# A change to a kernel

A Trainium2 kernel in Tile for eight cores. Each change is traced through the code before it is run; then its result is given, and at the end why.

## The inputs

From the reference program:

~~~python
kernel_name = 'mk_adj_resnorm_d4_adj_r2_c8e243'
~~~

The reference program's inputs, by name, type and shape, before any split over the cores:

~~~text
x: bfloat16 [4096, 64]
adj: bfloat16 [4096, 4096]
L0_gnn_W: bfloat16 [64, 64]
L0_gnn_b: bfloat16 [64]
L1_gnn_W: bfloat16 [64, 128]
L2_gnn_W: bfloat16 [64, 64]
L2_gnn_Theta: bfloat16 [64, 64]
L2_gnn_Wq: bfloat16 [64, 64]
L2_gnn_bq: bfloat16 [64]
L2_gnn_Wv: bfloat16 [64, 64]
L2_gnn_bv: bfloat16 [64]
L3_gnn_weight: bfloat16 [64, 64]
L3_gnn_bias: bfloat16 [64]
~~~

## The kernel

This version passes the check below. Parts that the changes do not touch are left out, as marked.

~~~python
import math
import concourse.bass as bass
from concourse import mybir
from concourse.masks import make_identity
F32 = mybir.dt.float32
BF = mybir.dt.bfloat16
Alu = mybir.AluOpType
Act = mybir.ActivationFunctionType
AX = mybir.AxisListType.X
GROUPS = [list(range(8))]
I16 = mybir.dt.int16
ENG = mybir.EngineType
STEP = 128.0
W_SCALE = 2.0**27
def input_shard_spec():
    return {}
def kernel(tc, ins, outs):
# ... lines 18 to 20 left out
    V, S, G, PE, SY = nc.vector, nc.scalar, nc.gpsimd, nc.tensor, nc.sync
# ... lines 22 to 25 left out
    with contextlib.ExitStack() as st:
        pool = st.enter_context(tc.sbuf_pool(name="sb", bufs=1))
        sm = st.enter_context(tc.sbuf_pool(name="sm", bufs=1))
        pbig = st.enter_context(tc.psum_pool(name="pbig", bufs=2))
        ptr = st.enter_context(tc.psum_pool(name="ptr", bufs=2))
        pmm = st.enter_context(tc.psum_pool(name="pmm", bufs=1))
        psm = st.enter_context(tc.psum_pool(name="psm", bufs=1))
        st.enter_context(tc.manual_schedule(engines={ENG.PE, ENG.DVE, ENG.Activation}))
        def gather(dst, src, pattern="R p f -> S p R f"):
            with tc.collective(replica_groups=GROUPS, shared_outs=[dst], sems=1) as cc:
                (recv,) = cc.sems
                kw = {"rearrange": pattern} if " S" in pattern.split("->")[0] else {"repeat": pattern}
                inc = cc.remote_dma_broadcast_einops(dst, src, remote_sem=recv, **kw)
                cc.wait_inc(recv, inc, acquire=[dst])
# ... lines 40 to 47 left out
        def load_A(t):
            for h in range(2):
                SY.dma_start(
# ... lines 51 to 55 left out
        SY.dma_start(out=xown[:], in_=x[bass.ds(row0, 512), :].rearrange("(t p) f -> p t f", p=128))
        def load(name, shape, src):
            w = pool.tile(shape, BF, name="w_" + name)
            SY.dma_start(out=w[:], in_=src)
            return w
        b0 = load("b0", [128, 64], ins["L0_gnn_b"][:].unsqueeze(0).to_broadcast([128, 64]))
# ... lines 62 to 67 stand in the diff
        def load_B(q):
            SY.dma_start(
                out=B[:, 4 * q : 4 * q + 4, :],
                in_=adj[q * 512 : (q + 1) * 512, bass.ds(row0, 512)].rearrange("(T p) c -> p T c", p=128),
            )
        for q in range(3):
            load_B(q)
# ... lines 75 to 84 stand in the diff
        identf = pool.tile([128, 128], F32, name="identf")
        make_identity(nc, identf[:])
        ones = pool.tile([128, 128], BF, name="ones")
# ... lines 88 to 98 stand in the diff
        V.scalar_tensor_tensor(out=tri[:], in0=ident[:], scalar=100 * STEP, in1=tri[:], op0=Alu.mult, op1=Alu.add)
        uwin = pool.tile([128, 64], BF, name="uwin")
        G.memset(uwin[:, 0:32], 1.0)
        G.memset(uwin[:, 32:64], 0.0)
        xaug = pool.tile([128, 32, 65], BF, name="xaug", tag="asb")
        G.memset(xaug[:, :, 64:65], 1.0)
        AT = pool.tile([128, 32, 512], BF, name="AT")
        HT = pool.tile([128, 32, 512], BF, name="HT")
        p0 = pmm.tile([128, 4, 65], F32, name="p0", tag="mm")
        def flip0(n):
            t, g = n // 4, n % 4
            wide = n % 2 == 0
            tp = (pbig if wide else ptr).tile([128, 8, 128], BF, name="tpw" if wide else "tp", tag="big" if wide else "tr")
            for k in range(8):
                T = g * 8 + k
                PE.transpose(tp[:, k, :], A[t][:, T * 128 : (T + 1) * 128], ident[:])
            dst = AT[:, g * 8 : g * 8 + 8, t * 128 : (t + 1) * 128]
            if n % 5 in (1, 3) and n < 15:
                S.activation(dst, tp[:], Act.Copy)
            else:
                V.tensor_copy(dst, tp[:])
        def agg0(n):
            t, g = n // 4, n % 4
            for T in range(8 * g, 8 * g + 8):
                PE.matmul(p0[:, t, :], lhsT=AT[:, T, t * 128 : (t + 1) * 128], rhs=xaug[:, T, :], start=(T == 0), stop=(T == 31))
        def xT_of(g):
            pt = ptr.tile([128, 8, 128], BF, name="pt", tag="tr")
            for k in range(8):
                T = 16 * g + 2 * k
# ... lines 128 to 131 left out
        def h0_of(g, xT0):
# ... lines 133 to 136 left out
            for a in range(2):
# ... lines 138 to 140 left out
                else:
                    S.activation(dst, ph[:, a * 8 : a * 8 + 8, :], Act.Copy)
        xTs = [xT_of(0), xT_of(1)]
        flip0(0)
        h0_of(0, xTs[0])
        flip0(1)
# ... lines 147 to 202 stand in the diff
                PE.transpose(p[:, t, :], xt[:, t, :], ident[:])
            xT = pool.tile([65, 512], BF, name="xT", tag="rowb")
# ... lines 205 to 231 stand in the diff
            V.tensor_scalar(AT[:, 4 * q : 4 * q + 4, :], AT[:, 4 * q : 4 * q + 4, :], 0.0, None, op0=Alu.not_equal)
        cnt = {}
        def w_count(t):
            if t == 0:
                cnt["p"] = psm.tile([128, 4, 32], F32, name="pcn", tag="sm")
            for T in range(32):
                PE.matmul(cnt["p"][:, t, :], lhsT=AT[:, T, t * 128 : (t + 1) * 128], rhs=uwin[:, 32 - T : 64 - T], start=(T == 0), stop=(T == 31))
            if t == 3:
                cnt["n"] = sm.tile([128, 4, 32], BF, name="cn", tag="xnd")
                S.activation(cnt["n"][:], cnt["p"][:], Act.Copy, scale=-STEP)
        def w_carry():
            pcr = ptr.tile([32, 4, 128], BF, name="pcr", tag="tr")
            for t in range(4):
                PE.transpose(pcr[:, t, :], cnt["n"][:, t, :], ident[:])
            S.activation(car[:].rearrange("a (t i) -> a t i", t=4), pcr[:], Act.Copy)
        w_done = [0]
        def w_fill(n, on_dve=False):
            for T in range(w_done[0], min(w_done[0] + n, 32)):
# ... lines 250 to 256 stand in the diff
            w_done[0] = min(w_done[0] + n, 32)
        Hp = [pool.tile([128, 4096], BF, name=f"Hp{t}") for t in range(4)]
        thv = []
# ... lines 260 to 294 stand in the diff
            V.tensor_scalar(ss[:], ss[:], 1e-16, None, op0=Alu.max)
            S.activation(ss[:], ss[:], Act.Ln)
            nrm = pool.tile([128, 4], F32, name="nrm", tag="nrm")
            S.activation(nrm[:], ss[:], Act.Exp, scale=0.5)
# ... lines 299 to 332 stand in the diff
            xnd = sm.tile([128, 4, 2, 64], BF, name="xnd", tag="xnd")
            for h in range(2):
# ... lines 335 to 341 stand in the diff
            xng = pool.tile([128, 8, 256], BF, name="xng", tag="xng")
            gather(xng[:], xns[:])
            pxf = psm.tile([64, 4, 128], F32, name="pxf", tag="sm")
            for t in range(4):
                PE.transpose(pxf[:, t, :], x[:, t, :], identf[:])
            xTf = sm.tile([64, 512], F32, name="xTf", tag="rowf")
            S.activation(xTf[:], pxf[:].rearrange("f t i -> f (t i)"), Act.Copy)
            q2 = psm.tile([128, 4, 128], F32, name="q2", tag="sm")
            for t in range(4):
# ... lines 351 to 357 stand in the diff
            V.tensor_scalar(asend[:, 32:36], asend[:, 32:36], 1e-16, None, op0=Alu.max)
# ... lines 359 to 365 stand in the diff
                f = sm.tile([128, 4], F32, name="f", tag="f", bufs=2)
                S.activation(f[:], mx[:], Act.Exp, bias=nm[:])
                return nm, f
            def row_sum(f, es):
                fs = sm.tile([128, 4], F32, name="fs", tag="fs", bufs=2)
                tot = sm.tile([128, 1], F32, name="tot", tag="tot", bufs=2)
                V.tensor_tensor_reduce(out=fs[:], in0=f[:], in1=es[:], op0=Alu.mult, op1=Alu.add, scale=1.0, scalar=0.0, accum_out=tot[:])
                return tot
            def chunks(lhs, rhs, place, out_exp, hooks, neg):
# ... lines 375 to 384 left out
                for n in range(16):
# ... lines 386 to 393 left out
                    V.tensor_tensor_reduce(out=hc, in0=pbv, in1=place(A[t][:], c), op0=Alu.mult, op1=Alu.max, scale=1.0, scalar=-3.0e38, accum_out=mx[:, c : c + 1])
                    neg(n, nx[:, c : c + 1], mx[:, c : c + 1])
                    hooks(n, t, c, mx, es, ess, True)
                    S.activation(out_exp(hc), hc, Act.Exp, bias=nx[:, c : c + 1], accum_out=es[:, c : c + 1])
# ... lines 398 to 402 left out
            if it == 0:
                for t in range(4):
                    later.append(lambda t=t: w_count(t))
# ... lines 406 to 412 stand in the diff
                tot = row_sum(rm[t][1], es)
                wb = sm.tile([128, 4], BF, name="wb", tag="wb", bufs=2)
                V.reciprocal(tot[:], tot[:])
                V.tensor_scalar(wb[:], rm[t][1][:], tot[:], None, op0=Alu.mult)
                column_sums(t, wb)
            def att_neg(n, o, i):
                (V if n >= 12 else G).tensor_scalar(o, i, -1.0, None, op0=Alu.mult)
            def att_hooks(n, t=0, c=0, mx=None, es=None, ess=None, early=False):
                if early or n < 0:
# ... lines 422 to 427 stand in the diff
                if c == 1 and t:
# ... lines 429 to 444 stand in the diff
            V.tensor_copy(asend[:, 0:32], pc[:])
            ag = pool.tile([128, 8, 36], F32, name="ag", tag="ag")
            gather(ag[:], asend[:])
            w_fill(1)
# ... lines 449 to 470 stand in the diff
                    for i in range(4):
                        r, a = 2 * q + i // 2, i % 2
                        for h in range(2):
                            T = 4 * r + 2 * h + a
                            PE.matmul(prs[q][64 * h : 64 * h + 64, i, :], lhsT=ident[0:32, T : T + 1].to_broadcast([32, 64]), rhs=cmT[:], start=True, stop=True)
                else:
                    V.tensor_tensor(out=xng[:, 2 * q : 2 * q + 2, :], in0=xng[:, 2 * q : 2 * q + 2, :], in1=prs[q][:].rearrange("p (r a) i -> p r (a i)", a=2), op=Alu.mult)
            prs = {}
            for q in (0, 1):
                mask_cols(q, 0)
                mask_cols(q, 1)
# ... lines 482 to 488 stand in the diff
                    T = g * 8 + k
                    PE.transpose(tp[:, k, :], Hp[t][:, T * 128 : (T + 1) * 128], ident[:])
                dst = HT[:, g * 8 : g * 8 + 8, t * 128 : (t + 1) * 128]
                if t >= 2 and g % 2:
                    V.tensor_copy(dst, tp[:])
                else:
                    S.activation(dst, tp[:], Act.Copy)
            def transposed(t):
                for g in range(4):
                    flip(t, g)
# ... lines 499 to 562 left out
            w_fill(3)
# ... lines 564 to 566 left out
            w_fill(2)
# ... lines 568 to 570 left out
            V.tensor_tensor(out=conn[:, 2:3], in0=conn[:, 2:3], in1=conn2[:], op=Alu.add)
            zs = sm.tile([128, 4], F32, name="zs", tag="zs")
            V.tensor_tensor(out=zs[:], in0=conn[:], in1=nrm[:], op=Alu.mult)
# ... lines 574 to 604 stand in the diff
                    for u in range(2):
                        T = 4 * r + 2 * k + u
                        for t in range(4):
                            PE.matmul(pa[:, r, u, :], lhsT=Hp[t][:, T * 128 : (T + 1) * 128], rhs=Tn[:, t, :], start=(t == 0), stop=(t == 3))
                S.activation(asb[:, k, 0:4, :, 0:64], pa[:, 0:4, :, :], Act.Copy)
                V.tensor_copy(asb[:, k, 4:8, :, 0:64], pa[:, 4:8, :, :])
                gather(ar[:, k, :, :], asb[:, k, :, :, :].rearrange("p r u f -> p r (u f)"), "R p S f -> S p R f")
            def edge_total(k):
                pr2 = psm.tile([128, 2, 65], F32, name="pr2", tag="sm")
                for r in range(8):
                    PE.matmul(pr2[:].rearrange("p u f -> p (u f)"), lhsT=ident[:], rhs=ar[:, k, r, :], start=(r == 0), stop=(r == 7))
# ... lines 616 to 668 stand in the diff
~~~

## The check

Each version is built for the chip and then run in the instruction-level simulator with its race detector on. The run must end, and the outputs must be finite and agree with the reference within bounds. A version can fail by a data race, a semaphore race, a deadlock, NaN or inf, wrong values, a read of memory that it has not written, or a refusal by the build. The simulator fills memory that was never written with NaN and refuses most reads of bytes that still belong to an earlier tile. Tile gives a tile its slot at its first write; tiles of one tag take their slots in the order in which the code first writes them, while other ready work may be reordered; a deadlock over slots is found when the kernel is built.

## Change 1, to the kernel above

~~~diff
--- before.py
+++ after.py
@@ -62,6 +62,8 @@
         W1 = load("W1", [64, 128], ins["L1_gnn_W"][:, :])
         W2 = load("W2", [64, 64], ins["L2_gnn_W"][:, :])
         Th = load("Th", [64, 64], ins["L2_gnn_Theta"][:, :])
+        bvb = load("bvb", [128, 64], ins["L2_gnn_bv"][:].unsqueeze(0).to_broadcast([128, 64]))
+        W3 = load("W3", [64, 64], ins["L3_gnn_weight"][:, :])
         load_A(2)
         load_A(3)
         B = pool.tile([128, 32, 512], BF, name="B")
@@ -75,10 +77,7 @@
         Wq = pool.tile([65, 64], BF, name="w_Wq")
         SY.dma_start(out=Wq[0:64, :], in_=ins["L2_gnn_Wq"][:, :])
         SY.dma_start(out=Wq[64:65, :], in_=ins["L2_gnn_bq"][:].unsqueeze(0))
-        Wv = pool.tile([65, 64], BF, name="w_Wv")
-        SY.dma_start(out=Wv[0:64, :], in_=ins["L2_gnn_Wv"][:, :])
-        SY.dma_start(out=Wv[64:65, :], in_=ins["L2_gnn_bv"][:].unsqueeze(0))
-        W3 = load("W3", [64, 64], ins["L3_gnn_weight"][:, :])
+        Wv = load("Wv", [64, 64], ins["L2_gnn_Wv"][:, :])
         b3 = load("b3", [128, 64], ins["L3_gnn_bias"][:].unsqueeze(0).to_broadcast([128, 64]))
         ident = pool.tile([128, 128], BF, name="ident")
         make_identity(nc, ident[:])
@@ -88,11 +87,13 @@
         G.memset(ones[:], 1.0)
         onesf = pool.tile([128, 128], F32, name="onesf")
         G.memset(onesf[:], 1.0)
-        zer2 = pool.tile([1, 256], BF, name="zer2")
-        G.memset(zer2[:], 0.0)
-        zer = zer2[:, 0:128]
+        zer = pool.tile([1, 128], BF, name="zer")
+        G.memset(zer[:], 0.0)
         epsc = pool.tile([128, 1], F32, name="epsc")
         G.memset(epsc[:], 1e-5)
+        WW = pool.tile([64, 128], F32, name="WW")
+        cen = pool.tile([64, 64], BF, name="cen")
+        V.tensor_scalar(cen[:], ident[0:64, 0:64], -1.0 / 64, None, op0=Alu.add)
         tri = pool.tile([128, 128], BF, name="tri")
         G.memset(tri[:], -STEP)
         G.affine_select(out=tri[:], in_=tri[:], pattern=[[-1, 128]], compare_op=Alu.is_gt, fill=0.0, base=0, channel_multiplier=1)
@@ -147,56 +148,75 @@
         h0_of(1, xTs[1])
         xb = pool.tile([128, 4, 64], F32, name="xb")
         V.tensor_tensor(out=xb[:], in0=xown[:], in1=b0[:].unsqueeze(1).to_broadcast([128, 4, 64]), op=Alu.add)
-        def layernorm(y, name, want_f32=True):
-            sq = sm.tile([128, 4, 64], F32, name="ln_q", tag="ln_q")
-            S.activation(sq[:], y[:], Act.Square)
-            s_ = sm.tile([128, 4], F32, name="ln_s", tag="ln_s")
-            V.tensor_reduce(out=s_[:], in_=y[:], axis=AX, op=Alu.add)
-            v = sm.tile([128, 4], F32, name="ln_v", tag="ln_v")
+        def ln_start(y, k):
+            h = slice(2 * k, 2 * k + 2)
+            sq = sm.tile([128, 2, 64], F32, name="ln_q", tag="ln_q", bufs=2)
+            S.activation(sq[:], y[:, h, :], Act.Square)
+            s_ = sm.tile([128, 2], F32, name="ln_s", tag="ln_s", bufs=2)
+            V.tensor_reduce(out=s_[:], in_=y[:, h, :], axis=AX, op=Alu.add)
+            v = sm.tile([128, 2], F32, name="ln_v", tag="ln_v", bufs=2)
             V.tensor_reduce(out=v[:], in_=sq[:], axis=AX, op=Alu.add)
-            m2 = sm.tile([128, 4], F32, name="ln_m2", tag="ln_m2")
+            m2 = sm.tile([128, 2], F32, name="ln_m2", tag="ln_m2", bufs=2)
             V.scalar_tensor_tensor(out=m2[:], in0=s_[:], scalar=1.0 / 64, in1=s_[:], op0=Alu.mult, op1=Alu.mult)
             V.tensor_tensor(out=v[:], in0=v[:], in1=m2[:], op=Alu.subtract)
+            return s_, v
+        def ln_rstd(v):
             S.activation(v[:], v[:], Act.Ln, bias=epsc[:], scale=1.0 / 64)
             S.activation(v[:], v[:], Act.Exp, scale=-0.5)
-            c = sm.tile([128, 4, 64], F32, name="ln_c", tag="ln_c")
-            V.scalar_tensor_tensor(out=c[:], in0=s_[:].unsqueeze(2).to_broadcast([128, 4, 64]), scalar=-1.0 / 64, in1=y[:], op0=Alu.mult, op1=Alu.add)
-            ob = sm.tile([128, 4, 64], BF, name=name + "b", tag="xs")
-            V.tensor_tensor(out=ob[:], in0=c[:], in1=v[:].unsqueeze(2).to_broadcast([128, 4, 64]), op=Alu.mult)
-            if not want_f32:
-                return ob, None
-            o = pool.tile([128, 4, 64], F32, name=name, tag="x2" if name == "x2" else "xa")
-            V.tensor_tensor(out=o[:], in0=c[:], in1=v[:].unsqueeze(2).to_broadcast([128, 4, 64]), op=Alu.mult)
-            return ob, o
-        for n in range(2, 16):
-            flip0(n)
-            if n >= 4:
-                agg0(n - 4)
-        for n in range(12, 16):
-            agg0(n)
+        def ln_out(out, y, k, s_, v):
+            h = slice(2 * k, 2 * k + 2)
+            c = sm.tile([128, 2, 64], F32, name="ln_c", tag="ln_c", bufs=2)
+            V.scalar_tensor_tensor(out=c[:], in0=s_[:].unsqueeze(2).to_broadcast([128, 2, 64]), scalar=-1.0 / 64, in1=y[:, h, :], op0=Alu.mult, op1=Alu.add)
+            V.tensor_tensor(out=out[:, h, :], in0=c[:], in1=v[:].unsqueeze(2).to_broadcast([128, 2, 64]), op=Alu.mult)
+        def ln_matmul(y, k, fill_y, w, n, after):
+            h = slice(2 * k, 2 * k + 2)
+            fill_y(k)
+            s_, v = ln_start(y, k)
+            yield
+            tT = psm.tile([64, 2, 128], F32, name="tT", tag="sm")
+            for u in range(2):
+                PE.transpose(tT[:, u, :], y[:, 2 * k + u, :], identf[:])
+            yT = sm.tile([64, 256], BF, name="yT", tag="yT", bufs=2)
+            S.activation(yT[:].rearrange("f (u i) -> f u i", u=2), tT[:], Act.Copy)
+            ln_rstd(v)
+            yield
+            q = pmm.tile([128, 2, n], F32, name="lnq", tag="mm")
+            for u in range(2):
+                PE.matmul(q[:, u, :], lhsT=yT[:, u * 128 : (u + 1) * 128], rhs=w, start=True, stop=True)
+            after(k, q, v)
+            yield s_, v
+        def run(*steps):
+            for z in steps:
+                r = next(z)
+            return r
+        def bc(v):
+            return v[:].unsqueeze(2).to_broadcast([128, 2, 64])
         y = sm.tile([128, 4, 64], F32, name="y", tag="y")
-        V.tensor_tensor(out=y[:], in0=p0[:, :, 0:64], in1=xb[:], op=Alu.add)
         rdeg = pool.tile([128, 4], F32, name="rdeg")
-        V.tensor_scalar(rdeg[:], p0[:, :, 64], 1.0, None, op0=Alu.max)
-        V.reciprocal(rdeg[:], rdeg[:])
-        x1b, x1 = layernorm(y, "x1")
-        tW = psm.tile([64, 5, 64], BF, name="tW", tag="sm")
-        PE.transpose(tW[:, 0, :], W1[:, 0:64], ident[0:64, 0:64])
-        PE.transpose(tW[:, 1, :], W1[:, 64:128], ident[0:64, 0:64])
-        PE.transpose(tW[:, 2, :], W2[:], ident[0:64, 0:64])
-        w1T = pool.tile([64, 2, 64], BF, name="w1T")
-        V.tensor_copy(w1T[:], tW[:, 0:2, :])
-        w2T = pool.tile([64, 64], BF, name="w2T")
-        V.tensor_copy(w2T[:], tW[:, 2, :])
-        prod = psm.tile([64, 64], F32, name="prod", tag="sm")
-        PE.matmul(prod[:], lhsT=w2T[:], rhs=Th[:], start=True, stop=True)
-        WW = pool.tile([64, 128], F32, name="WW")
-        V.tensor_copy(WW[:, 0:64], W2[:])
-        V.tensor_copy(WW[:, 64:128], prod[:])
-        def send(xs):
-            xg = pool.tile([128, 8, 256], BF, name="xg", tag="xg", bufs=1)
-            gather(xg[:], xs[:].rearrange("p t f -> p (t f)"))
-            return xg[:].rearrange("p r (t f) -> p (r t) f", t=4)
+        x1a = sm.tile([128, 4, 64], F32, name="x1a", tag="xnd")
+        w1c = pool.tile([64, 128], BF, name="w1c")
+        wvc = pool.tile([64, 64], BF, name="wvc")
+        w3c = pool.tile([64, 64], BF, name="w3c")
+        def y_0(k):
+            h = slice(2 * k, 2 * k + 2)
+            V.tensor_tensor(out=y[:, h, :], in0=p0[:, h, 0:64], in1=xb[:, h, :], op=Alu.add)
+            V.tensor_scalar(rdeg[:, h], p0[:, h, 64], 1.0, None, op0=Alu.max)
+        def halves(name):
+            xg = pool.tile([128, 2, 8, 128], BF, name=name, tag="xg", bufs=1)
+            return xg
+        def send(xg, k, xs):
+            gather(xg[:, k, :, :], xs[:].rearrange("p u f -> p (u f)"))
+        def rhs_of(xg):
+            return lambda k, r, u: xg[:, k, r, 64 * u : 64 * u + 64]
+        def spmm_tiles(name):
+            return [pbig.tile([128, 2, 512], F32, name=f"{name}{b}", tag="big") for b in range(2)]
+        def spmm(P, lhsT, rhs, k, b):
+            for w in range(2):
+                t = 2 * b + w
+                for r in range(8):
+                    for u in range(2):
+                        T = 4 * r + 2 * k + u
+                        PE.matmul(P[b][:, w, 0:64], lhsT=lhsT[:, T, t * 128 : (t + 1) * 128], rhs=rhs(k, r, u), start=(k == 0 and r + u == 0), stop=(k == 1 and r + u == 8))
         def own_T(xt):
             p = psm.tile([64, 4, 128], BF, name="oT", tag="sm")
             for t in range(4):
@@ -205,27 +225,84 @@
             G.memset(xT[64:65, :], 1.0)
             V.tensor_copy(xT[0:64, :].rearrange("f (t i) -> f t i", t=4), p[:])
             return xT
-        x1T = own_T(x1b)
-        q1 = psm.tile([128, 4, 128], F32, name="q1", tag="sm")
-        for t in range(4):
-            PE.matmul(q1[:, t, :], lhsT=x1T[0:64, t * 128 : (t + 1) * 128], rhs=w1T[:].rearrange("k a f -> k (a f)"), start=True, stop=True)
-        y1s = sm.tile([128, 4, 64], BF, name="y1s", tag="ys")
-        V.tensor_copy(y1s[:], q1[:, :, 64:128])
-        xg = send(y1s)
+        xg1 = halves("xg1")
+        def after_0(k, q, v):
+            ys = sm.tile([128, 2, 64], BF, name="y1s", tag="ys", bufs=2)
+            V.tensor_tensor(out=ys[:], in0=q[:, :, 64:128], in1=bc(v), op=Alu.mult)
+            send(xg1, k, ys)
+            V.tensor_tensor(out=x1a[:, 2 * k : 2 * k + 2, :], in0=q[:, :, 0:64], in1=bc(v), op=Alu.mult)
+        def weight_products():
+            tW = psm.tile([64, 5, 64], BF, name="tW", tag="sm")
+            PE.transpose(tW[:, 0, :], W1[:, 0:64], ident[0:64, 0:64])
+            PE.transpose(tW[:, 1, :], W1[:, 64:128], ident[0:64, 0:64])
+            PE.transpose(tW[:, 2, :], W2[:], ident[0:64, 0:64])
+            wT = pool.tile([64, 3, 64], BF, name="wT")
+            V.tensor_copy(wT[:], tW[:, 0:3, :])
+            prod = psm.tile([64, 5, 64], F32, name="prod", tag="sm")
+            PE.matmul(prod[:, 0, :], lhsT=wT[:, 2, :], rhs=Th[:], start=True, stop=True)
+            PE.matmul(prod[:, 1:3, :], lhsT=cen[:], rhs=wT[:, 0:2, :], start=True, stop=True)
+            PE.matmul(prod[:, 3, :], lhsT=cen[:], rhs=Wv[:], start=True, stop=True)
+            PE.matmul(prod[:, 4, :], lhsT=cen[:], rhs=W3[:], start=True, stop=True)
+            S.activation(WW[:, 0:64], W2[:], Act.Copy)
+            S.activation(w1c[:].rearrange("k (a f) -> k a f", a=2), prod[:, 1:3, :], Act.Copy)
+            V.tensor_copy(WW[:, 64:128], prod[:, 0, :])
+            V.tensor_copy(wvc[:], prod[:, 3, :])
+            V.tensor_copy(w3c[:], prod[:, 4, :])
+        c0 = [ln_matmul(y, k, y_0, w1c[:], 128, after_0) for k in range(2)]
+        x1 = pool.tile([128, 4, 64], F32, name="x1", tag="xa")
+        for n in range(2, 16):
+            flip0(n)
+            if n >= 4:
+                agg0(n - 4)
+            if n == 11:
+                weight_products()
+                run(c0[0])
+            if n == 13:
+                run(c0[0])
+            if n == 15:
+                s0, v0 = run(c0[0])
+        for n in range(12, 16):
+            agg0(n)
+        run(c0[1], c0[1])
+        s1, v1 = run(c0[1])
+        V.reciprocal(rdeg[:], rdeg[:])
+        ln_out(x1, y, 0, s0, v0)
+        ln_out(x1, y, 1, s1, v1)
         for q in range(3, 8):
-            G.tensor_copy(B[0:1, 4 * q, 0:1], xg[0:1, 0, 0:1])
+            G.tensor_copy(B[0:1, 4 * q, 0:1], xg1[0:1, 1, 0, 0:1])
             load_B(q)
-        x1a = sm.tile([128, 4, 64], F32, name="x1a", tag="xnd")
-        S.activation(x1a[:], q1[:, :, 0:64], Act.Copy)
-        p1 = pmm.tile([128, 4, 64], F32, name="p1", tag="mm")
-        for t in range(4):
-            for T in range(32):
-                PE.matmul(p1[:, t, :], lhsT=AT[:, T, t * 128 : (t + 1) * 128], rhs=xg[:, T, :], start=(T == 0), stop=(T == 31))
-        y = sm.tile([128, 4, 64], F32, name="y1", tag="y")
-        V.tensor_tensor(out=y[:], in0=p1[:], in1=rdeg[:].unsqueeze(2).to_broadcast([128, 4, 64]), op=Alu.mult)
-        V.tensor_tensor(out=y[:], in0=y[:], in1=x1a[:], op=Alu.add)
-        V.scalar_tensor_tensor(out=y[:], in0=y[:], scalar=0.0, in1=x1[:], op0=Alu.max, op1=Alu.add)
-        x2b, x2 = layernorm(y, "x2")
+        yl = sm.tile([128, 4, 64], F32, name="y1", tag="y")
+        def y_1(k):
+            h = slice(2 * k, 2 * k + 2)
+            V.tensor_tensor(out=yl[:, h, :], in0=P1[k][:, :, 0:64], in1=rdeg[:, h].unsqueeze(2).to_broadcast([128, 2, 64]), op=Alu.mult)
+            V.tensor_tensor(out=yl[:, h, :], in0=yl[:, h, :], in1=x1a[:, h, :], op=Alu.add)
+            V.scalar_tensor_tensor(out=yl[:, h, :], in0=yl[:, h, :], scalar=0.0, in1=x1[:, h, :], op0=Alu.max, op1=Alu.add)
+        xgv = None
+        def after_1(k, q, v):
+            vs = sm.tile([128, 2, 64], BF, name="vs", tag="ys", bufs=2)
+            tmp = sm.tile([128, 2, 64], F32, name="vt", tag="ln_c", bufs=2)
+            V.tensor_tensor(out=tmp[:], in0=q[:], in1=bc(v), op=Alu.mult)
+            V.tensor_tensor(out=vs[:], in0=tmp[:], in1=bvb[:].unsqueeze(1).to_broadcast([128, 2, 64]), op=Alu.add)
+            send(xgv, k, vs)
+        P1 = spmm_tiles("p1")
+        c1 = [ln_matmul(yl, k, y_1, wvc[:], 64, after_1) for k in range(2)]
+        r1 = rhs_of(xg1)
+        spmm(P1, AT, r1, 0, 0)
+        spmm(P1, AT, r1, 0, 1)
+        spmm(P1, AT, r1, 1, 0)
+        run(c1[0])
+        spmm(P1, AT, r1, 1, 1)
+        xgv = halves("xgv")
+        run(c1[0])
+        run(c1[1])
+        s0, v0 = run(c1[0])
+        run(c1[1])
+        s1, v1 = run(c1[1])
+        x2 = pool.tile([128, 4, 64], F32, name="x2", tag="x2")
+        ln_out(x2, yl, 0, s0, v0)
+        ln_out(x2, yl, 1, s1, v1)
+        x2b = sm.tile([128, 4, 64], BF, name="x2b", tag="xs")
+        V.tensor_copy(x2b[:], x2[:])
         ATi = AT[:].bitcast(I16)
         car = pool.tile([32, 512], BF, name="car")
         def w_mask(q):
@@ -250,7 +327,7 @@
                 pk = ptr.tile([128, 512], F32, name="pk", tag="tr")
                 PE.matmul(pk[:], lhsT=tri[:], rhs=AT[:, T, :], start=True, stop=False)
                 PE.matmul(pk[:], lhsT=ident[0:32, T : T + 1].to_broadcast([32, 128]), rhs=car[:], start=False, stop=True)
-                if on_dve and T % 2:
+                if on_dve and (on_dve > 1 or T % 2):
                     V.tensor_scalar(ATi[:, T, :], pk[:], 0.0, None, op0=Alu.max)
                 else:
                     S.activation(ATi[:, T, :], pk[:], Act.Relu)
@@ -260,35 +337,28 @@
         for it in range(2):
             th = 0.000244 + (1.0 - math.exp(-0.1 * it)) * (0.0003 - 0.000244)
             thv.append(th)
-        def allmax(src):
+        def allmax(src, scale, mid=None):
             m = sm.tile([128, 1], F32, name="am", tag="am")
             V.tensor_reduce(out=m[:], in_=src, axis=AX, op=Alu.max)
             p = psm.tile([1, 128], F32, name="amp", tag="sm")
             PE.transpose(p[:], m[:], identf[:])
             m1 = sm.tile([1, 1], F32, name="am1", tag="am1")
             V.tensor_reduce(out=m1[:], in_=p[:], axis=AX, op=Alu.max, negate=True)
-            p2 = psm.tile([128, 1], F32, name="amp2", tag="sm")
+            p2 = pmm.tile([128, 1], F32, name="amp2", tag="mm")
             PE.matmul(p2[:], lhsT=onesf[0:1, :], rhs=m1[:], start=True, stop=True)
             r = sm.tile([128, 1], F32, name="amr", tag="amr")
-            V.tensor_copy(r[:], p2[:])
+            V.tensor_scalar(r[:], p2[:], scale, None, op0=Alu.mult)
             return r
         x, xbf = x2, x2b
         for it in range(2):
             th = 0.000244 + (1.0 - math.exp(-0.1 * it)) * (0.0003 - 0.000244)
-            xT = own_T(xbf)
-            tht = pool.tile([128, 128], F32, name="tht", tag="tht")
-            G.memset(tht[:], th)
-            pv = psm.tile([128, 4, 64], F32, name="pv", tag="sm")
-            for t in range(4):
-                PE.matmul(pv[:, t, :], lhsT=xT[:, t * 128 : (t + 1) * 128], rhs=Wv[:], start=True, stop=True)
-            vs = sm.tile([128, 4, 64], BF, name="vs", tag="ys")
-            V.tensor_copy(vs[:], pv[:])
-            xg = send(vs)
+            if it == 0:
+                xT = own_T(x2b)
             pq = psm.tile([64, 512], F32, name="pq", tag="sm")
             PE.matmul(pq[:], lhsT=Wq[:], rhs=xT[:], start=True, stop=True)
             QT = sm.tile([64, 512], BF, name="QT", tag="QT")
             S.activation(QT[:], pq[:], Act.Copy, scale=0.125)
-            sq = sm.tile([128, 4, 64], F32, name="sqx", tag="ln_q")
+            sq = sm.tile([128, 4, 64], F32, name="sqx", tag="y")
             S.activation(sq[:], x[:], Act.Square)
             ss = sm.tile([128, 4], F32, name="ss", tag="ss")
             V.tensor_reduce(out=ss[:], in_=sq[:], axis=AX, op=Alu.add)
@@ -299,34 +369,45 @@
             rin = sm.tile([128, 4], F32, name="rin", tag="rin")
             V.tensor_scalar(rin[:], nrm[:], 1e-8, None, op0=Alu.max)
             V.reciprocal(rin[:], rin[:])
-            xn = sm.tile([128, 2, 2, 64], BF, name="xn", tag="xn")
+            xn = sm.tile([128, 2, 2, 64], BF, name="xn", tag="yT", bufs=2)
             for h in range(2):
                 V.tensor_tensor(out=xn[:, :, h, :], in0=x[:, 2 * h : 2 * h + 2, :], in1=rin[:, 2 * h : 2 * h + 2].unsqueeze(2).to_broadcast([128, 2, 64]), op=Alu.mult)
             efs = pool.tile([64, 512], BF, name="efs", tag="efs")
+            gtg = pool.tile([64, 2, 8, 256], BF, name="gtg", tag="G8")
             ges = [None] * 4
+            pgs = [pbig.tile([128, 2, 512], F32, name=f"pg{b}", tag="big") for b in range(2)]
+            def edge_features(k, cb):
+                for r in range(8):
+                    for u in range(2):
+                        PE.matmul(pgs[cb // 2][:, cb % 2, 0:64], lhsT=B[:, 4 * r + 2 * k + u, cb * 128 : (cb + 1) * 128], rhs=xgv[:, k, r, 64 * u : 64 * u + 64], start=(k == 0 and r + u == 0), stop=(k == 1 and r + u == 8))
+            def ef_copy(cb):
+                ges[cb] = sm.tile([128, 64], BF, name="ge", tag="ge", bufs=2)
+                V.tensor_copy(ges[cb][:], pgs[cb // 2][:, cb % 2, 0:64])
             def ef_T(cb):
                 pe2 = ptr.tile([64, 128], BF, name="pe2", tag="tr")
                 PE.transpose(pe2[:], ges[cb][:], ident[:])
                 V.tensor_copy(efs[:, cb * 128 : (cb + 1) * 128], pe2[:])
-            if it == 0:
-                w_mask(0)
-                w_mask(1)
-            else:
-                w_fill(4)
+                if cb % 2:
+                    gather(gtg[:, cb // 2, :, :], efs[:, (cb - 1) * 128 : (cb + 1) * 128])
+            if it == 1:
+                w_fill(2, True)
             for cb in range(4):
-                pg = pbig.tile([128, 64], F32, name="pg", tag="big")
-                for T in range(32):
-                    PE.matmul(pg[:], lhsT=B[:, T, cb * 128 : (cb + 1) * 128], rhs=xg[:, T, :], start=(T == 0), stop=(T == 31))
-                if cb:
-                    ef_T(cb - 1)
-                ges[cb] = sm.tile([128, 64], BF, name="ge", tag="ge")
-                V.tensor_copy(ges[cb][:], pg[:])
-                if it == 0 and cb < 3:
-                    w_mask(2 + 2 * cb)
-                    w_mask(3 + 2 * cb)
+                edge_features(0, cb)
+                if it == 0:
+                    w_mask(2 * cb)
+                    w_mask(2 * cb + 1)
+            edge_features(1, 0)
+            ef_copy(0)
+            edge_features(1, 1)
+            ef_copy(1)
+            ef_T(0)
+            edge_features(1, 2)
+            ef_T(1)
+            ef_copy(2)
+            edge_features(1, 3)
+            ef_copy(3)
+            ef_T(2)
             ef_T(3)
-            gtg = pool.tile([64, 8, 512], BF, name="gtg", tag="G8")
-            gather(gtg[:], efs[:])
             pn = ptr.tile([128, 6, 128], BF, name="pn", tag="tr")
             for a in range(2):
                 PE.transpose(pn[:, a, :], xn[:, a, :, :].rearrange("p h f -> p (h f)"), ident[:])
@@ -335,7 +416,7 @@
                 V.tensor_copy(xnd[:, 2 * h : 2 * h + 2, :, :], xn[:, :, h, :].unsqueeze(2).to_broadcast([128, 2, 2, 64]))
             for t in range(4):
                 PE.transpose(pn[:, 2 + t, :], xnd[:, t, :, :].rearrange("p d f -> p (d f)"), ident[:])
-            xns = sm.tile([128, 256], BF, name="xns", tag="xns")
+            xns = sm.tile([128, 256], BF, name="xns", tag="yT", bufs=2)
             V.tensor_copy(xns[:].rearrange("p (a i) -> p a i", a=2), pn[:, 0:2, :])
             xno = sm.tile([128, 512], BF, name="xno", tag="xno")
             V.tensor_copy(xno[:].rearrange("p (a i) -> p a i", a=4), pn[:, 2:6, :])
@@ -351,7 +432,7 @@
                 PE.matmul(q2[:, t, :], lhsT=xTf[:, t * 128 : (t + 1) * 128], rhs=WW[:], start=True, stop=True)
             T0 = pool.tile([128, 4, 64], F32, name="T0", tag="T0")
             S.activation(T0[:], q2[:, :, 64:128], Act.Copy)
-            xw = sm.tile([128, 4, 64], F32, name="xw", tag="ln_c")
+            xw = sm.tile([128, 4, 64], F32, name="xw", tag="y")
             S.activation(xw[:], q2[:, :, 0:64], Act.Square)
             asend = sm.tile([128, 36], F32, name="asend", tag="asend")
             V.tensor_reduce(out=asend[:, 32:36], in_=xw[:], axis=AX, op=Alu.add)
@@ -359,7 +440,7 @@
             S.activation(asend[:, 32:36], asend[:, 32:36], Act.Ln)
             S.activation(asend[:, 32:36], asend[:, 32:36], Act.Exp, scale=0.5)
             pc = pmm.tile([128, 32], F32, name="pc", tag="mm")
-            PE.matmul(pc[:], lhsT=zer, rhs=zer[:, 0:32], start=True, stop=False)
+            PE.matmul(pc[:], lhsT=zer[:], rhs=zer[:, 0:32], start=True, stop=False)
             def row_max(mx):
                 nm = sm.tile([128, 1], F32, name="nm", tag="nm", bufs=2)
                 V.tensor_reduce(out=nm[:], in_=mx[:], axis=AX, op=Alu.max, negate=True)
@@ -406,7 +487,7 @@
             def column_sums(t, w):
                 def part(q):
                     for T in range(8 * q, 8 * q + 8):
-                        PE.matmul(pc[:, T : T + 1], lhsT=Hp[t][:, T * 128 : (T + 1) * 128], rhs=w[:, q : q + 1], start=False, stop=(t == 3 and T == 31))
+                        PE.matmul(pc[:, T : T + 1], lhsT=Hp[t][:, T * 128 : (T + 1) * 128], rhs=w[:, 2 * (T % 4 // 2) + T // 16 : 2 * (T % 4 // 2) + T // 16 + 1], start=False, stop=(t == 3 and T == 31))
                 for q in range(4):
                     later.append(lambda q=q: part(q))
             def weights(t, es):
@@ -422,6 +503,8 @@
                     return
                 if later:
                     later.pop(0)()
+                if it == 0 and n == 6:
+                    w_carry()
                 if c == 3:
                     rm[t] = row_max(mx)
                     rm["es3"] = es
@@ -429,16 +512,13 @@
                     weights(t - 1, ess[t - 1])
             chunks(
                 lambda t, c: QT[:, t * 128 : (t + 1) * 128],
-                lambda c, h: gtg[:, 2 * c + h, :],
-                lambda z, c: z[:, c * 1024 : (c + 1) * 1024],
+                lambda c, h: gtg[:, c // 2, 4 * (c % 2) + 2 * h : 4 * (c % 2) + 2 * h + 2, :],
+                lambda z, c: z.rearrange("p (r c) -> p r c", c=512)[:, 4 * (c % 2) : 4 * (c % 2) + 4, 256 * (c // 2) : 256 * (c // 2) + 256],
                 lambda hc: hc,
                 att_hooks,
                 att_neg,
             )
-            if it == 0:
-                w_carry()
-            else:
-                w_fill(2, True)
+            w_fill(2, 2)
             weights(3, rm["es3"])
             for z in later:
                 z()
@@ -449,22 +529,21 @@
             imp = sm.tile([128, 8, 4], F32, name="imp", tag="imp")
             V.tensor_reduce(out=imp[:].rearrange("p r t -> p (r t)"), in_=ag[:, :, 0:32].rearrange("p r c -> p c r"), axis=AX, op=Alu.add)
             V.scalar_tensor_tensor(out=imp[:], in0=imp[:], scalar=1.0 / 4096, in1=ag[:, :, 32:36], op0=Alu.mult, op1=Alu.add)
-            V.tensor_scalar(imp[:], imp[:], 0.5, None, op0=Alu.mult)
-            impT = psm.tile([32, 128], F32, name="impT", tag="sm")
+            impT = ptr.tile([32, 128], F32, name="impT", tag="tr")
             PE.transpose(impT[:], imp[:].rearrange("p r t -> p (r t)"), identf[:])
-            iT = sm.tile([32, 128], F32, name="iT", tag="QT")
-            S.activation(iT[:], impT[:], Act.Copy)
-            nmx = allmax(imp[:].rearrange("p r t -> p (r t)"))
+            nmx = allmax(imp[:].rearrange("p r t -> p (r t)"), 0.5)
+            w_fill(1)
             ei = sm.tile([128, 32], F32, name="ei", tag="ei")
             eis = sm.tile([128, 1], F32, name="eis", tag="eis")
-            S.activation(ei[:], imp[:].rearrange("p r t -> p (r t)"), Act.Exp, bias=nmx[:], accum_out=eis[:])
-            S.activation(iT[:], iT[:], Act.Exp, bias=nmx[0:32, :])
+            S.activation(ei[:], imp[:].rearrange("p r t -> p (r t)"), Act.Exp, bias=nmx[:], scale=0.5, accum_out=eis[:])
+            iT = sm.tile([32, 128], F32, name="iT", tag="QT")
+            S.activation(iT[:], impT[:], Act.Exp, bias=nmx[0:32, :], scale=0.5)
             pS = psm.tile([128, 1], F32, name="pS", tag="sm")
-            PE.matmul(pS[:], lhsT=tht[:], rhs=eis[:], start=True, stop=True)
+            PE.matmul(pS[:], lhsT=onesf[:], rhs=eis[:], start=True, stop=True)
             cmT = sm.tile([32, 128], BF, name="cmT", tag="cmT")
-            V.tensor_scalar(cmT[:], iT[:], pS[0:32, :], None, op0=Alu.is_ge)
+            V.tensor_scalar(cmT[:], iT[:], 1.0 / th, pS[0:32, :], op0=Alu.mult, op1=Alu.is_ge)
             cm = sm.tile([128, 32], F32, name="cm", tag="cm")
-            V.tensor_scalar(cm[:], ei[:], pS[:], None, op0=Alu.is_ge)
+            V.tensor_scalar(cm[:], ei[:], 1.0 / th, pS[:], op0=Alu.mult, op1=Alu.is_ge)
             def mask_cols(q, part):
                 if part == 0:
                     prs[q] = ptr.tile([128, 4, 128], F32, name="pr", tag="tr")
@@ -482,7 +561,7 @@
             toff = sm.tile([128, 4], F32, name="toff", tag="toff")
             conn = pool.tile([128, 4], F32, name="conn", tag="conn")
             acc = pmm.tile([128, 36], F32, name="acc", tag="mm")
-            PE.matmul(acc[:], lhsT=zer, rhs=zer[:, 0:36], start=True, stop=False)
+            PE.matmul(acc[:], lhsT=zer[:], rhs=zer[:, 0:36], start=True, stop=False)
             def flip(t, g):
                 tp = ptr.tile([128, 8, 128], BF, name="tp", tag="tr")
                 for k in range(8):
@@ -574,31 +653,32 @@
             zg = pool.tile([128, 8, 4], F32, name="zg", tag="zg")
             gather(zg[:], zs[:])
             column_degrees(3)
-            flip(2, 0)
-            flip(2, 1)
-            asb = pool.tile([128, 2, 8, 2, 65], BF, name="asb", tag="asb")
-            for k in range(2):
-                V.tensor_copy(asb[:, k, :, :, 64], acc[:, 0:32].rearrange("p (r t) -> p r t", t=4)[:, :, 2 * k : 2 * k + 2])
+            w_fill(1)
             dv = pool.tile([128, 4], F32, name="dv", tag="dv")
             V.tensor_scalar(dv[:], conn[:], 1e-6, None, op0=Alu.max)
             S.activation(dv[:], dv[:], Act.Ln)
             S.activation(dv[:], dv[:], Act.Exp, scale=-0.5)
             fac = sm.tile([128, 4], F32, name="fac", tag="fac")
             V.scalar_tensor_tensor(out=fac[:], in0=conn[:], scalar=0.0, in1=dv[:], op0=Alu.is_gt, op1=Alu.mult)
-            nz = allmax(zg[:].rearrange("p r t -> p (r t)"))
+            V.scalar_tensor_tensor(out=fac[:], in0=toff[:], scalar=1.0, in1=fac[:], op0=Alu.is_lt, op1=Alu.mult)
+            V.tensor_tensor(out=T0[:], in0=T0[:], in1=fac[:].unsqueeze(2).to_broadcast([128, 4, 64]), op=Alu.mult)
+            nz = allmax(zg[:].rearrange("p r t -> p (r t)"), 1.0)
             ez = sm.tile([128, 32], F32, name="ez", tag="ei")
             ezs = sm.tile([128, 1], F32, name="ezs", tag="ezs")
             S.activation(ez[:], zg[:].rearrange("p r t -> p (r t)"), Act.Exp, bias=nz[:], accum_out=ezs[:])
             eo = sm.tile([128, 4], F32, name="eo", tag="eo")
             S.activation(eo[:], zs[:], Act.Exp, bias=nz[:])
             pZ = psm.tile([128, 1], F32, name="pZ", tag="sm")
-            PE.matmul(pZ[:], lhsT=tht[:], rhs=ezs[:], start=True, stop=True)
-            V.scalar_tensor_tensor(out=fac[:], in0=eo[:], scalar=pZ[:], in1=fac[:], op0=Alu.is_ge, op1=Alu.mult)
-            V.scalar_tensor_tensor(out=fac[:], in0=toff[:], scalar=1.0, in1=fac[:], op0=Alu.is_lt, op1=Alu.mult)
-            Tn = sm.tile([128, 4, 64], BF, name="Tn", tag="ys")
-            V.tensor_tensor(out=Tn[:], in0=T0[:], in1=fac[:].unsqueeze(2).to_broadcast([128, 4, 64]), op=Alu.mult)
+            PE.matmul(pZ[:], lhsT=onesf[:], rhs=ezs[:], start=True, stop=True)
+            nmask = sm.tile([128, 4], F32, name="nmask", tag="nmask")
+            V.tensor_scalar(nmask[:], eo[:], 1.0 / th, pZ[:], op0=Alu.mult, op1=Alu.is_ge)
+            Tn = sm.tile([128, 4, 64], BF, name="Tn", tag="xs")
+            V.tensor_tensor(out=Tn[:], in0=T0[:], in1=nmask[:].unsqueeze(2).to_broadcast([128, 4, 64]), op=Alu.mult)
+            asb = pool.tile([128, 2, 8, 2, 65], BF, name="asb", tag="asb")
+            for k in range(2):
+                V.tensor_copy(asb[:, k, :, :, 64], acc[:, 0:32].rearrange("p (r t) -> p r t", t=4)[:, :, 2 * k : 2 * k + 2])
             ar = pool.tile([128, 2, 8, 130], BF, name="ar", tag="G8")
-            agg = pool.tile([128, 2, 8, 128], BF, name="agg", tag="xg", bufs=1)
+            agg = halves("agg")
             def edge_sums(k):
                 pa = pbig.tile([128, 8, 2, 64], F32, name="pa", tag="big")
                 for r in range(8):
@@ -616,53 +696,93 @@
                 de = sm.tile([128, 2], F32, name="de", tag="de", bufs=2)
                 V.tensor_scalar(de[:], pr2[:, :, 64], 1e-6, None, op0=Alu.max)
                 V.reciprocal(de[:], de[:])
-                an = sm.tile([128, 2, 64], BF, name="an", tag="an", bufs=2)
+                an = sm.tile([128, 2, 64], BF, name="an", tag="ys", bufs=2)
                 V.tensor_tensor(out=an[:], in0=pr2[:, :, 0:64], in1=de[:].unsqueeze(2).to_broadcast([128, 2, 64]), op=Alu.mult)
                 gather(agg[:, k, :, :], an[:].rearrange("p u f -> p (u f)"))
-            def messages(k):
-                for t in range(4):
-                    for r in range(8):
-                        for u in range(2):
-                            T = 4 * r + 2 * k + u
-                            PE.matmul(pm2[:, t, :], lhsT=HT[:, T, t * 128 : (t + 1) * 128], rhs=agg[:, k, r, 64 * u : 64 * u + 64], start=False, stop=(k == 1 and t == 3 and r == 7 and u == 1))
             edge_sums(0)
             edge_sums(1)
-            pm2 = pmm.tile([128, 4, 64], F32, name="pm2", tag="mm")
-            PE.matmul(pm2[:].rearrange("p t f -> p (t f)"), lhsT=zer, rhs=zer2[:], start=True, stop=False)
             edge_total(0)
+            flip(2, 0)
+            flip(2, 1)
+            edge_total(1)
             flip(2, 2)
             flip(2, 3)
-            edge_total(1)
             transposed(3)
-            messages(0)
+            PM = spmm_tiles("pm")
+            ra = rhs_of(agg)
+            spmm(PM, HT, ra, 0, 0)
+            spmm(PM, HT, ra, 0, 1)
             w_fill(1)
-            messages(1)
-            xmb = None
+            spmm(PM, HT, ra, 1, 0)
+            def relu_dv(out, k):
+                V.scalar_tensor_tensor(out=out, in0=PM[k][:, :, 0:64], scalar=0.0, in1=dv[:, 2 * k : 2 * k + 2].unsqueeze(2).to_broadcast([128, 2, 64]), op0=Alu.max, op1=Alu.mult)
+            xn_ = pool.tile([128, 4, 64], F32, name="xmsg", tag="xmsg")
             if it == 0:
                 xmb = sm.tile([128, 4, 64], BF, name="xmb", tag="xs")
-                V.scalar_tensor_tensor(out=xmb[:], in0=pm2[:], scalar=0.0, in1=dv[:].unsqueeze(2).to_broadcast([128, 4, 64]), op0=Alu.max, op1=Alu.mult)
-            xn_ = pool.tile([128, 4, 64], F32, name="xmsg", tag="xmsg")
-            V.scalar_tensor_tensor(out=xn_[:], in0=pm2[:], scalar=0.0, in1=dv[:].unsqueeze(2).to_broadcast([128, 4, 64]), op0=Alu.max, op1=Alu.mult)
-            x, xbf = xn_, xmb
-        y = sm.tile([128, 4, 64], F32, name="y2", tag="y")
-        V.tensor_tensor(out=y[:], in0=x2[:], in1=x[:], op=Alu.add)
-        w_fill(4)
-        x3b, x3 = layernorm(y, "x3")
-        x3T = own_T(x3b)
-        ps3 = psm.tile([128, 4, 64], F32, name="ps3", tag="sm")
-        for t in range(4):
-            PE.matmul(ps3[:, t, :], lhsT=x3T[0:64, t * 128 : (t + 1) * 128], rhs=W3[:], start=True, stop=True)
-        s3s = sm.tile([128, 4, 64], BF, name="s3s", tag="ys")
-        V.tensor_copy(s3s[:], ps3[:])
-        xg = send(s3s)
-        w_fill(32)
+                xT = pool.tile([65, 512], BF, name="xT", tag="rowb")
+                G.memset(xT[64:65, :], 1.0)
+                xgv = halves("xgv")
+                def v_first(k):
+                    relu_dv(xmb[:, 2 * k : 2 * k + 2, :], k)
+                def v_T(k):
+                    oT = psm.tile([64, 2, 128], BF, name="oT2", tag="sm")
+                    for u in range(2):
+                        PE.transpose(oT[:, u, :], xmb[:, 2 * k + u, :], ident[:])
+                    V.tensor_copy(xT[0:64, 256 * k : 256 * k + 256].rearrange("f (u i) -> f u i", u=2), oT[:])
+                def v_send(k):
+                    pv = pmm.tile([128, 2, 64], F32, name="pv", tag="mm")
+                    for u in range(2):
+                        PE.matmul(pv[:, u, :], lhsT=xT[0:64, 256 * k + 128 * u : 256 * k + 128 * u + 128], rhs=Wv[:], start=True, stop=True)
+                    vs = sm.tile([128, 2, 64], BF, name="vs", tag="ys", bufs=2)
+                    V.tensor_tensor(out=vs[:], in0=pv[:], in1=bvb[:].unsqueeze(1).to_broadcast([128, 2, 64]), op=Alu.add)
+                    send(xgv, k, vs)
+                v_first(0)
+                spmm(PM, HT, ra, 1, 1)
+                v_T(0)
+                v_first(1)
+                v_send(0)
+                v_T(1)
+                v_send(1)
+                relu_dv(xn_[:, 0:2, :], 0)
+                relu_dv(xn_[:, 2:4, :], 1)
+                x = xn_
+        y3 = sm.tile([128, 4, 64], F32, name="y2", tag="y")
+        def y_2(k):
+            h = slice(2 * k, 2 * k + 2)
+            relu_dv(xn_[:, h, :], k)
+            V.tensor_tensor(out=y3[:, h, :], in0=xn_[:, h, :], in1=x2[:, h, :], op=Alu.add)
+        xg3 = halves("xg3")
+        def after_2(k, q, v):
+            ss3 = sm.tile([128, 2, 64], BF, name="s3s", tag="ys", bufs=2)
+            V.tensor_tensor(out=ss3[:], in0=q[:], in1=bc(v), op=Alu.mult)
+            send(xg3, k, ss3)
+        c2 = [ln_matmul(y3, k, y_2, w3c[:], 64, after_2) for k in range(2)]
+        run(c2[0])
+        spmm(PM, HT, ra, 1, 1)
+        run(c2[0])
+        run(c2[1])
+        s0, v0 = run(c2[0])
+        run(c2[1])
+        w_fill(2)
+        s1, v1 = run(c2[1])
+        w_fill(32, True)
+        x3 = pool.tile([128, 4, 64], F32, name="x3", tag="xa")
+        ln_out(x3, y3, 0, s0, v0)
+        ln_out(x3, y3, 1, s1, v1)
         V.tensor_tensor(out=xb[:], in0=x3[:], in1=b3[:].unsqueeze(1).to_broadcast([128, 4, 64]), op=Alu.add)
-        p3 = pmm.tile([128, 4, 64], F32, name="p3", tag="mm")
-        for t in range(4):
-            for T in range(32):
-                PE.matmul(p3[:, t, :], lhsT=AT[:, T, t * 128 : (t + 1) * 128], rhs=xg[:, T, :], start=(T == 0), stop=(T == 31))
-        y = sm.tile([128, 4, 64], F32, name="y3", tag="y")
-        V.scalar_tensor_tensor(out=y[:], in0=p3[:], scalar=W_SCALE, in1=xb[:], op0=Alu.mult, op1=Alu.add)
-        x4b, _ = layernorm(y, "x4", want_f32=False)
-        xf = send(x4b)
-        SY.dma_start(out=out[:, :].rearrange("(T p) f -> p T f", p=128), in_=xf)
+        P3 = spmm_tiles("p3")
+        r3 = rhs_of(xg3)
+        spmm(P3, AT, r3, 0, 0)
+        spmm(P3, AT, r3, 0, 1)
+        xg4 = halves("xg4")
+        y4 = sm.tile([128, 4, 64], F32, name="y3", tag="y")
+        x4 = sm.tile([128, 4, 64], BF, name="x4", tag="xs")
+        for k in range(2):
+            spmm(P3, AT, r3, 1, k)
+            h = slice(2 * k, 2 * k + 2)
+            V.scalar_tensor_tensor(out=y4[:, h, :], in0=P3[k][:, :, 0:64], scalar=W_SCALE, in1=xb[:, h, :], op0=Alu.mult, op1=Alu.add)
+            s_, v_ = ln_start(y4, k)
+            ln_rstd(v_)
+            ln_out(x4, y4, k, s_, v_)
+            gather(xg4[:, k, :, :], x4[:, h, :].rearrange("p u f -> p (u f)"))
+            SY.dma_start(out=out[:, :].rearrange("(r k u p) f -> k p r u f", r=8, k=2, u=2)[k], in_=xg4[:, k, :, :].rearrange("p r (u f) -> p r u f", u=2))
~~~

### Trace

1. Hunks in order.
- Loads: adds `bvb`, moves `W3` earlier, shrinks `Wv` to [64, 64] without its bias row.
- Constants: `zer` becomes [1, 128]; `WW` moves up; new `cen` is ident − 1/64.
- Layernorm is split into halves `ln_start`, `ln_rstd`, `ln_out` and the generator `ln_matmul`, which uses PSUM tag "sm" for `tT` and tag "mm" for `lnq`. `spmm_tiles` takes both "big" slots.
- Layer 0: `weight_products` and steps of `c0` are interleaved with `flip0`/`agg0`.
- Layer 1: `P1`, `xg1`, `xgv` halves (tag "xg"), `x2b` in "xs".
- `w_fill`: a new value 2 of `on_dve`.
- `allmax`: `amp2` moves from psm "sm" to pmm "mm" and takes a scale.
- Edge features: `pgs`, `gtg` halves, `ge` with two slots, `xn` and `xns` in "yT".
- Attention: column placement, `column_sums` index, `w_carry` moved to n == 6.
- Threshold: `onesf` and 1/th replace `tht`; `impT` goes to "tr".
- Tail of the iteration: `asb` copies move behind `allmax(zg)`; messages, last layer and output run by halves.

2. New constants. `V.tensor_scalar(cen[:], ident[0:64, 0:64], -1.0 / 64, None, op0=Alu.add)` reads `ident` after `make_identity`, a few lines up. Multiplying by it on the contraction side subtracts the feature mean: cen.T @ W equals W minus its column mean. The per-row rstd then multiplies the product, so (y − mean)·W·rstd holds. `WW` is filled by `S.activation(WW[:, 0:64], ...)` and by the copy from `prod[:, 0, :]`, ahead of the `q2` matmul. These names have writers.

3. `weight_products` at n = 11. `tW` is 5·64·2 = 640 bytes, `prod` is 5·64·4 = 1280 bytes, each within one 2 KiB bank. `tW` is read by `V.tensor_copy(wT[:], ...)` before `prod` is written, so the single "sm" slot hands over. The four matmuls into `prod` each start and stop on their own; a later start clears written-bits, not data (the Trainium skill's page on PSUM). Nothing accumulates there, so the values survive.

4. Does `y_0(0)` at n = 11 read finished sums? At n = 11, `agg0(7)` has just been issued: t = 7 // 4 = 1, g = 3, T = 24..31, with stop at 31. Rows t = 0 and 1 of `p0` are complete, and `h` is 0:2. The data are right.

5. Which slot does `lnq` get at n = 15? The line is `q = pmm.tile([128, 2, n], F32, name="lnq", tag="mm")`, and pmm is opened with `bufs=1`. The untouched line `p0 = pmm.tile([128, 4, 65], F32, name="p0", tag="mm")` uses the same pool and tag, with no `bufs` override. Both share one slot, one bank. Could a second bank exist? pbig is 2 × 4 KiB (4 banks), ptr 2, pmm 1, psm 1: all 8 banks are taken.

6. Trip by trip for `c0[0]`. n = 11: first step, `y_0(0)` and `ln_start`. n = 13: second step, transposes into `tT` (psm), copy to `yT`, `ln_rstd`. n = 15: `flip0(15)`, `agg0(11)` (t = 2, g = 3), then the third step, `PE.matmul(q[:, u, :], lhsT=yT[...], rhs=w, start=True, stop=True)`. This is the first write of `lnq`, so it needs the "mm" slot.

7. Is `p0` finished by then? After the loop comes `for n in range(12, 16): agg0(n)`, four calls of 8 matmuls each into `p0[:, 3, :]`, 32 matmuls on PE. After those, `run(c0[1], c0[1])` enters `y_0(1)`, which reads `p0[:, 2:4, 0:64]` and `p0[:, 2:4, 64]` on DVE. A tile's release depends on all its accessors, so `p0` gives up its slot only after those 32 matmuls and the DVE reads.

8. Can PE run `agg0(12)` past the waiting `lnq` matmul? The context is `tc.manual_schedule(engines={ENG.PE, ENG.DVE, ENG.Activation})`, which by its name keeps these engines in the order the code writes. The Trainium skill's page on TensorE also states that MATMULs start and complete in program order; only LDWEIGHTS moves ahead. Under that order the `lnq` matmul waits for the release of `p0`, and that release waits for PE instructions queued behind the same matmul. That is a cycle over a slot. The removed code had no such overlap: it ran all of `agg0` and both reads of `p0` before any later "mm" tile.

9. Second place with the same shape: `amp2`. It is now `p2 = pmm.tile([128, 1], F32, name="amp2", tag="mm")`. On the first use, `allmax(imp, 0.5)`, the earlier holder `pc` has already been read by `V.tensor_copy(asend[:, 0:32], pc[:])`, so the slot is free. On the second use, `allmax(zg, 1.0)`, the holder is `acc`. Its reads `V.tensor_copy(asb[:, k, :, :, 64], acc[:, 0:32]...)` now come after `Tn`, which depends on `nmask`, `pZ`, `ezs`, `nz` and so on `amp2`. DVE's `V.tensor_scalar(r[:], p2[:], scale, ...)` stands ahead of the `asb` copies in DVE order. Thus `amp2` waits for `acc`, `acc` for the `asb` copies, and those for `r`, which waits for `amp2`. A second cycle in the written order, met later.

10. Accumulation in `spmm`. A tile [128, 2, 512] F32 gives each w its own bank. Start falls at k = 0, r = u = 0; a middle trip, r = 3, u = 1, has neither flag; stop falls at k = 1, r = 7, u = 1 (r + u = 8, the only such pair). One group per bank, so no start clears another group. `P1` follows the last `flip0` copies; `pgs` follows the reads of `P1` or of `PM`. This order closes.

11. Slot "xg". `xgv` is first written by `after_1(0)`, after `spmm(P1, AT, r1, 1, 1)` has been written; `agg` follows the last edge features; the next `xgv` is first sent after `spmm(PM, HT, ra, 1, 1)`. The readers are ahead of the writer each time.

12. Column mapping. The chunk c takes `gtg[:, c // 2, 4 * (c % 2) + ...]` and places it at r = 4(c % 2)..+3, offset 256(c // 2). For column block T, r = T // 4 and half = T % 4 // 2, so c = 2·half + T // 16. The index in `column_sums` is the same: T = 0 gives 0, T = 18 gives 3, T = 31 gives 3. The values agree.

13. Threshold. ei/th ≥ sum replaces ei ≥ th·sum, with `onesf` as the sum matrix; the immediate and the [P, 1] pointer scalar are both allowed operands. `exp(0.5·imp − 0.5·max)` matches the removed halving of `imp`.

14. Weighing. The arithmetic of the rewrite holds at every place traced. The cycle of step 8 comes first in the code and does not depend on timing: one "mm" slot, `p0` still being accumulated, and a PE matmul into the next "mm" tile ahead of the remaining accumulation. The `acc`/`amp2` cycle of step 9 is independent of it. Slot deadlocks are found when the kernel is built, so the forecast is a deadlock. The remaining doubt is whether the schedule would let the later `agg0` matmuls overtake.

Verdict before the run: it deadlocks (chance of passing: 8 in 100).

### Result

The version deadlocked.

~~~text
concourse.bass_interp.DeadlockException: Deadlock detected!
Tile xT_2473 (needed by I-2474, InstMemset from kernel.py::723) is waiting for a slot of tag 'rowb' of pool 'sb' (bufs=1); all of that tag's slots are held by xT_851.
Tile lnq_552 (needed by I-553, InstMatmult from kernel.py::185) is waiting for a slot of tag 'mm' of pool 'pmm' (bufs=1); all of that tag's slots are held by p0_193.
If the tiles on a line above must be live at the same time, raise bufs= for their tag or give some of them another tag.
Core 0, ins I-554, InstMatmult from kernel.py::185 deadlocked waiting for instruction I-553, InstMatmult from kernel.py::185 to start in instruction I-554
Core 0, ins I-556, InstTensorTensor from kernel.py::231 deadlocked waiting for instruction I-554, InstMatmult from kernel.py::185 to complete in instruction I-556
Core 0, ins I-556, InstTensorTensor from kernel.py::231 deadlocked waiting for instruction I-553, InstMatmult from kernel.py::185 to complete in instruction I-556
Core 0, ins I-560, InstRemoteDMABroadcastHostgenTriggerAnt from kernel.py::38 deadlocked waiting for instruction I-556, InstTensorTensor from kernel.py::231 to complete in instruction I-560
Core 0, ins I-561, InstRemoteWaitInc from kernel.py::39 deadlocked waiting for instruction I-560, InstRemoteDMABroadcastHostgenTriggerAnt from kernel.py::38 to complete in instruction I-561
Core 0, ins I-562, InstTensorTensor from kernel.py::233 deadlocked waiting for instruction I-554, InstMatmult from kernel.py::185 to complete in instruction I-562
Core 0, ins I-562, InstTensorTensor from kernel.py::233 deadlocked waiting for instruction I-553, InstMatmult from kernel.py::185 to complete in instruction I-562
Core 0, ins I-562, InstTensorTensor from kernel.py::233 deadlocked waiting for instruction I-556, InstTensorTensor from kernel.py::231 to start in instruction I-562
[cut]
~~~

## Trying a fix

Step 8 found it: `lnq_552`, first written by I-553 at line 185, waits for the one "mm" slot held by `p0_193`. `xT_2473` on "rowb" is a later waiter. The "sm" slot is free there. Step 9's `acc`/`amp2` cycle is mended likewise.

~~~diff
--- before.py
+++ after.py
@@ -181,5 +181,5 @@
             ln_rstd(v)
             yield
-            q = pmm.tile([128, 2, n], F32, name="lnq", tag="mm")
+            q = psm.tile([128, 2, n], F32, name="lnq", tag="sm")
             for u in range(2):
                 PE.matmul(q[:, u, :], lhsT=yT[:, u * 128 : (u + 1) * 128], rhs=w, start=True, stop=True)
@@ -345,5 +345,5 @@
             m1 = sm.tile([1, 1], F32, name="am1", tag="am1")
             V.tensor_reduce(out=m1[:], in_=p[:], axis=AX, op=Alu.max, negate=True)
-            p2 = pmm.tile([128, 1], F32, name="amp2", tag="mm")
+            p2 = psm.tile([128, 1], F32, name="amp2", tag="sm")
             PE.matmul(p2[:], lhsT=onesf[0:1, :], rhs=m1[:], start=True, stop=True)
             r = sm.tile([128, 1], F32, name="amr", tag="amr")
~~~

At n == 15 `tT` has been copied to `yT`, so `lnq` gets "sm" while `p0` keeps accumulating. Each later `tT` follows the DVE reads of the previous `lnq`. `amp2` follows the reduction that reads `amp`, and no longer waits for `acc`. `lnq` takes at most 1024 bytes, within one bank, so PSUM stays at 8 banks. The doubt is a later fault of this large change, in its halved gathers or in left-out lines. Chance of passing: 77 in 100.

The patched version was refused by the build.

~~~text
ValueError: Unable to balance aps with more than 3 dims for APs out and xg4_4213 with shapes [128, 8, 2, 64] and [128, 16, 1, 64]; aps [[64, 128], [32768, 8], [8192, 2], [1, 64]] and [[2048, 128], [64, 16], [1, 1], [1, 64]]
Generated at kernel.py:788
ant_traceback:   File "test.py", line 546, in test_kernel
_ret = kernel(tc, ins, outs)
File "kernel.py", line 788, in kernel
SY.dma_start(out=out[:, :].rearrange("(r k u p) f -> k p r u f", r=8, k=2, u=2)[k], in_=xg4[:, k, :, :].rearrange("p r (u f) -> p r u f", u=2))
[cut]
~~~

### A second try, on top of the first

The first run's deadlock lines are gone and the build now stops at another fault, line 788, the store added by the change; this is a hidden fault, not a fresh one from the patch. The message prints `out` as [128, 8, 2, 64] with steps 64, 32768, 8192, 1. Row (4r + 2k + u) * 128 + p gives r a step of 4 * 128 * 64 = 32768 and u one of 128 * 64 = 8192, so r and u cannot merge. In `xg4`, r steps 128 and u steps 64, so they merge to 16 with step 64. Matching both sides needs four dims: p, r, u and f; the limit is 3. A repair must drop one. One store per `u` leaves p, r, f on both sides and keeps the store by halves. No other printed DMA in the change needs four.

~~~diff
--- before.py
+++ after.py
@@ -786,3 +786,4 @@
             ln_out(x4, y4, k, s_, v_)
             gather(xg4[:, k, :, :], x4[:, h, :].rearrange("p u f -> p (u f)"))
-            SY.dma_start(out=out[:, :].rearrange("(r k u p) f -> k p r u f", r=8, k=2, u=2)[k], in_=xg4[:, k, :, :].rearrange("p r (u f) -> p r u f", u=2))
+            for u in range(2):
+                SY.dma_start(out=out[:, :].rearrange("(r k u p) f -> k u p r f", r=8, k=2, u=2)[k][u], in_=xg4[:, k, :, 64 * u : 64 * u + 64])
~~~

Each store now has [128, 8, 64] on both sides: steps 64, 32768, 1 in `out`, and a partition step, 128, 1 in `xg4`. The four stores write disjoint rows, 4096 in all, each once. Each reads a half that its `gather` has filled, so the receive count is awaited. No slot changes. The remaining risk is a race or a wrong value in the simulator, which this version has not visibly reached yet. Chance of passing: 77 in 100.

The patched version passed the check.

The run confirms the two patches together: no slot deadlock is left, and the stores of three dimensions build and give right values in the simulator; the patched version was not run on a chip. It cures both faults. `lnq` and `tT` now share one slot, so a half's transposes wait for the reads of the other half's product, and each half is stored by two DMAs. That moving `amp2` was needed is not proven, since no run tested it alone.

## Why change 1 failed

The deciding rule is that a tile of a one-slot tag waits for every access of the present holder. The message shows the wait for the held slot, the check says that a slot is given at the first write, and the order in which PE issues comes from the code. Before the change all of `agg0` and both reads of `p0` stood ahead of the next "mm" tile, and the `asb` copies stood ahead of the second `allmax`.

The second fault has its own rule, which the build's message gives: the two sides of a DMA must be matched in at most 3 dimensions. Before the change the final store moved a whole tile, where the row blocks ran at one step on both sides. Cutting the output into halves by `k` broke that single step on the side of `out`.

On a chip. The build stops while the instructions are being ordered, so no program exists and nothing reaches a chip.

The trace in hindsight. The forecast was right, and steps 5 to 8 reached the reported pair.

Step 11's "The readers are ahead of the writer each time" holds for the handovers it lists but not for the whole "xg" slot: for `xg4`, which it leaves out, the gather of half 0 stands before `spmm(P3, AT, r3, 1, 1)`, which still reads `xg3`. No cycle follows, since PE does not wait for that gather.

Step 8 read the meaning of `manual_schedule` from its name. The result settles step 14's doubt: the later `agg0` matmuls did not overtake.

Step 9's `acc`/`amp2` cycle follows from the code, but the printed message does not name it. The patched version does not have it.

The trace did not count the dimensions of the last store, so the refusal that the deadlock hid was not foreseen.

To carry over. When a change interleaves a later stage into an accumulation on a manually ordered engine, list for each single-slot tag every remaining write and read of the current holder, and check that none has to wait for the first write of the next tile of that tag, whether by the order of its own engine or through the data and slots that it needs. An access that only stands later in the code, on an engine that does not wait for that write, closes no cycle, as with `xg4`. When it also cuts a transfer into parts, count the dimensions that both sides of the DMA need after merging.
